# A change to a kernel

A Trainium2 kernel in raw Bass. Each change is traced through the code before it is run; then its result is given, and at the end why.

## The inputs

The reference program's inputs, by name, type and shape:

~~~text
x: float32 [64, 128, 256]
adj: float32 [64, 128, 128]
L0_gnn_Wv: float32 [256, 256]
L0_gnn_bv: float32 [256]
L0_gnn_aw: float32 [512, 1]
L0_gnn_ab: float32 [1]
L0_gnn_Wk: float32 [3, 256, 256]
L0_gnn_bk: float32 [3, 256]
L1_gnn_Wp: float32 [8, 256, 32]
L1_gnn_bp: float32 [8, 32]
L1_gnn_C: float32 [8, 32, 32]
L2_gnn_W_qk: float32 [128, 256]
L2_gnn_W_v: float32 [256, 256]
L3_gnn_W1: float32 [256, 256]
L3_gnn_b1: float32 [256]
L3_gnn_W2: float32 [256, 256]
L3_gnn_b2: float32 [256]
L3_gnn_W3: float32 [256, 256]
L3_gnn_b3: float32 [256]
~~~

## The kernel

This version passes the check below. Parts that the changes do not touch are left out, as marked.

~~~python
from contextlib import ExitStack
import concourse.bass as bass
from concourse import mybir
F32 = mybir.dt.float32
F32R = mybir.dt.float32r
ALU = mybir.AluOpType
ACT = mybir.ActivationFunctionType
AX_X = mybir.AxisListType.X
P = 128
B = 64
D = 256
C = D // P
G = 4
GROUPS = B // G
PAIRS = G // 2
H = 8
DH = D // H
QH = P // DH
E = 64
QK = 2 * E
EPS = 1e-5
TINY = 1e-12
SLOPE = 0.2
W_Y2, Y2W = 0, D + 2
W_Z = W_Y2 + C * Y2W
W_H = W_Z + C * D
W_P = W_H + C * D
W_QKV, QKVW = W_P + C * D, D + QK
W_S1 = W_QKV + C * QKVW
W_END = W_S1 + C * D
class Turn:
    def __init__(self, engine, group):
        self.engine, self.group, self.known = engine, group, {}
    def wait(self, semaphore, each, k=None):
        k = each if k is None else k
        if isinstance(self.group, int):
            value = self.group * each + k
            if value > 0:
                self.engine.wait_ge(semaphore, value)
            return
        if (each, k) not in self.known:
            self.known[each, k] = self.engine.snap(self.group * each + k)
        self.engine.wait_ge(semaphore, self.known[each, k])
def build(nc, x, xT, aT, wraw, wvT, awc, bvc, ab, bk, bpc, cT, b1c, b2c, w23, b3, out):
    with ExitStack() as ctx:
        def sb(name, shape, dt=F32):
            return ctx.enter_context(nc.sbuf_tensor(name, shape, dt))
        def sem(name):
            return ctx.enter_context(nc.semaphore(name))
# ... lines 50 to 57 left out
        z_const = sb("z_const", [P, 1])
        bk_row = sb("bk_row", [1, 3, D])
        row_raw = sb("row_raw", [1, D])
        row = sb("row", [2, D], F32R)
# ... lines 62 to 68 left out
        ident = sb("ident", [P, P])
        ones = sb("ones", [P, P])
        ones_r = sb("ones_r", [2, P], F32R)
# ... lines 72 to 76 left out
        xa_hi = sb("xa_hi", [P, C, G, P], F32R)
        xa_lo = sb("xa_lo", [P, C, G, P], F32R)
        adj_a = sb("adj_a", [P, G, P])
        y2 = sb("y2", [P, G, Y2W])
        zsum = sb("zsum", [P, G, P])
        zrelu = sb("zrelu", [P, G, P])
        zexp = sb("zexp", [P, G, P])
        alpha = sb("alpha", [P, G, P])
        rsum = sb("rsum", [P, G])
        rrec = sb("rrec", [P, G])
        trans = sb("trans", [P, G, P])
        zed = sb("zed", [P, G, D])
        ya = sb("ya", [P, G, D])
        x1 = sb("x1", [P, G, D])
# ... lines 91 to 94 left out
        xc_t = sb("xc_t", [P, C, G, P])
        attn = sb("attn", [P, PAIRS, QH, C, 2, P])
        x2 = sb("x2", [P, G, D])
        x2_kept = sb("x2_kept", [P, G, D])
        x3 = sb("x3", [P, G, D])
        adj_b = sb("adj_b", [P, G, P])
        x2_hi = sb("x2_hi", [P, C, G, P], F32R)
# ... lines 102 to 104 left out
        wsum = sb("wsum", [P, G])
        wmax = sb("wmax", [G, 1])
        wbias = sb("wbias", [G, 1])
        wexp = sb("wexp", [G, P])
        wden = sb("wden", [G, 1])
        wrec = sb("wrec", [G, 1])
        wnorm = sb("wnorm", [G, P])
        wcol = sb("wcol", [P, G])
        yb = sb("yb", [P, G, D])
        x3b = sb("x3b", [P, G, D])
        x3_hi = sb("x3_hi", [P, C, G, P], F32R)
# ... lines 116 to 125 left out
        ve = [sb(f"ve{n}", [P, G]) for n in range(4)]
        rs = [sb(f"rs{n}", [P, G]) for n in range(4)]
        ps = ctx.enter_context(nc.psum_tensor("ps", [P, 8, 512], F32))
        def bank(n):
            return ps[:, n, :]
        def half(n, j):
            return ps[:, n, j * D:(j + 1) * D]
        def quarter(n, b):
            return ps[:, n, b * P:(b + 1) * P]
        w_loaded = sem("w_loaded")
        c_zeroed = sem("c_zeroed")
        c_loaded = sem("c_loaded")
        consts = sem("consts")
        ident_ready = sem("ident_ready")
        seed_ready = sem("seed_ready")
        wva_mm = sem("wva_mm")
        wva_sb = sem("wva_sb")
        zb_sb = sem("zb_sb")
        z_const_ready = sem("z_const_ready")
# ... lines 145 to 159 left out
        si_mm = sem("si_mm")
        zsum_ready = sem("zsum_ready")
        zrelu_ready = sem("zrelu_ready")
        zexp_ready = sem("zexp_ready")
        alpha_ready = sem("alpha_ready")
        rsum_mm = sem("rsum_mm")
        rsum_ready = sem("rsum_ready")
        rrec_ready = sem("rrec_ready")
        rt_mm = sem("rt_mm")
        trans_ready = sem("trans_ready")
        xw0_mm = sem("xw0_mm")
        zed_mm = sem("zed_mm")
        zed_ready = sem("zed_ready")
        h_mm = sem("h_mm")
        x1t_mm = sem("x1t_mm")
        x1_hi_ready = sem("x1_hi_ready")
        x1_lo_ready = sem("x1_lo_ready")
# ... lines 177 to 183 left out
        score_ready = sem("score_ready")
        attn_ready = sem("attn_ready")
        xh_mm = sem("xh_mm")
        x2t_mm = sem("x2t_mm")
        x2_hi_ready = sem("x2_hi_ready")
        x2_lo_ready = sem("x2_lo_ready")
        x2_kept_ready = sem("x2_kept_ready")
# ... lines 191 to 193 left out
        qak_ready = sem("qak_ready")
# ... lines 195 to 202 left out
        wcol_ready = sem("wcol_ready")
        x3b_ready = sem("x3b_ready")
        x3t_mm = sem("x3t_mm")
# ... lines 206 to 218 left out
        y_ready = [sem(f"ln{n}_in_ready") for n in range(4)]
# ... lines 220 to 222 left out
        rs_ready = [sem(f"ln{n}_rs_ready") for n in range(4)]
        x_ready = [sem(f"ln{n}_out_ready") for n in range(4)]
        plain_loads = [(w_raw[:, 0:W_Y2 + C * Y2W].rearrange("p (c w) -> p c w", c=C)[:, :, 0:D],
                        wraw[:, 0:C * D].rearrange("p (c w) -> p c w", c=C)),
# ... lines 227 to 230 left out
        W_LOADS = 16 * len(plain_loads)
        CONSTS = 5
# ... lines 233 to 236 left out
        def _(sp):
            for dst, src in plain_loads:
                sp.dma_start(dst, src).then_inc(w_loaded, 16)
            sp.wait_ge(c_zeroed, 1)
            for h in range(H):
                r = DH * (h % QH)
                sp.dma_start(c_t[r:r + DH, h // QH, r:r + DH], cT[h]).then_inc(c_loaded, 16)
            sp.wait_ge(row_lo_ready, 1)
            sp.dma_start(row[1:2].bitcast(F32), row_lo[:].bitcast(F32)).then_inc(row_moved, 16)
            def load_xt(g):
                t = Turn(sp, g)
                t.wait(xa_lo_ready, 1, 0)
                sp.dma_start(xa_t[:], xT[g]).then_inc(xt_loaded, 16)
            def load_x(g):
                t = Turn(sp, g)
                t.wait(y_ready[0], 2, 0)
                sp.dma_start(xa[:], x_dram[g]).then_inc(x_loaded, 16)
            def load_adj_a(g):
                t = Turn(sp, g)
                t.wait(score_ready, 4, 0)
                sp.dma_start(adj_a[:], aT[g]).then_inc(adj_a_loaded, 16)
            def load_adj_b(g):
                t = Turn(sp, g)
                t.wait(o_mm, 2, 0)
                sp.dma_start(adj_b[:], aT[g]).then_inc(adj_b_loaded, 16)
            def store(g):
                t = Turn(sp, g)
                t.wait(x_ready[3], 1)
                sp.dma_start(out_dram[g], x4[:]).then_inc(stored, 16)
            def body(g, more=True, b=True, c=True):
                if more:
                    load_xt(g + 1)
                    load_x(g + 1)
                if c:
                    store(g - 2)
                if b:
                    load_adj_b(g - 1)
                if more:
                    load_adj_a(g + 1)
            load_xt(0)
            load_x(0)
            load_adj_a(0)
            body(0, b=False, c=False)
            body(1, c=False)
            body(2)
            with sp.Fori(3, GROUPS - 1) as g:
# ... lines 283 to 288 left out
        def _(pe):
            def product(dst, left, right, start, stop):
                pe.matmul(dst, left[1], right[0], start=start, stop=False, skip_group_check=True)
                pe.matmul(dst, left[0], right[1], start=False, stop=False, skip_group_check=True)
                return pe.matmul(dst, left[0], right[0], start=False, stop=stop, skip_group_check=True)
            def weights(at, width, c):
                a = at + c * width
                return w_hi[:, a:a + width], w_lo[:, a:a + width]
            def split(hi, lo, c, b):
                return hi[:, c, b, :], lo[:, c, b, :]
            def rows_times(dst, hi, lo, b, at, width, start, stop):
                for c in range(C):
                    mm = product(dst, split(hi, lo, c, b), weights(at, width, c),
                                 start and c == 0, stop and c == C - 1)
                return mm
            def turn_rows(src, first, done):
                for c in range(C):
                    for b in range(G):
                        mm = pe.transpose(quarter(first + c, b), src[:, b, c * P:(c + 1) * P], ident[:])
                    mm.then_inc(done, 1)
            def a_y2(t, p):
                t.wait(xa_hi_ready, 1)
                t.wait(xa_lo_ready, 1)
                t.wait(y_ready[1], 2, 0)
                for b in (2 * p, 2 * p + 1):
                    mm = rows_times(ps[:, b, 0:Y2W], xa_hi, xa_lo, b, W_Y2, Y2W, True, True)
                mm.then_inc(y2_mm, 1)
            def a_xw1(t, b):
                t.wait(y2_ready, 2)
                rows_times(half(2 + b // 2, b % 2), xa_hi, xa_lo, b, W_Z, D, b % 2 == 0, False)
            def a_si(t):
                t.wait(y2_ready, 2)
                for b in range(G):
                    mm = pe.transpose(quarter(0, b), y2[:, b, D + 1:D + 2].broadcast_to([P, P]), ident[:])
                mm.then_inc(si_mm, 1)
            def a_rsum(t):
                t.wait(alpha_ready, 1)
                for b in range(G):
                    mm = pe.matmul(ps[:, 1, b:b + 1], alpha[:, b, :], ones[:, 0:1], start=True, stop=True)
                mm.then_inc(rsum_mm, 1)
            def a_rt(t):
                t.wait(rrec_ready, 1)
                for b in range(G):
                    mm = pe.transpose(quarter(1, b), rrec[:, b:b + 1].broadcast_to([P, P]), ident[:])
                mm.then_inc(rt_mm, 1)
            def a_xw0(t, p):
                if p == 0:
                    t.wait(zsum_ready, 1)
                else:
                    t.wait(trans_ready, 1)
                for j in range(2):
                    pe.matmul(half(p, j), ones_r[:], row[:], start=(j == 0), stop=False, skip_group_check=True)
                    mm = rows_times(half(p, j), xa_hi, xa_lo, 2 * p + j, W_H, D, False, False)
                if p:
                    mm.then_inc(xw0_mm, 1)
            def a_ty2(t):
                t.wait(trans_ready, 1)
                for b in range(G):
                    mm = pe.matmul(half(2 + b // 2, b % 2), trans[:, b, :], y2[:, b, 0:D],
                                   start=False, stop=True, skip_group_check=True)
                    if b % 2:
                        mm.then_inc(zed_mm, 1)
            def a_tz(t):
                for p in range(PAIRS):
                    t.wait(zed_ready, 2, p + 1)
                    for j in range(2):
                        b = 2 * p + j
                        mm = pe.matmul(half(p, j), trans[:, b, :], zed[:, b, :],
                                       start=False, stop=True, skip_group_check=True)
                    mm.then_inc(h_mm, 1)
            def a_x1t(t):
                t.wait(x_ready[0], 1)
                turn_rows(x1, 2, x1t_mm)
            def a_xpt(t):
                t.wait(x1_hi_ready, 2)
                t.wait(x1_lo_ready, 2)
                for m in range(C):
                    for c in range(C):
                        w = W_P + c * D + m * P
                        mm = product(bank(m), (w_hi[:, w:w + P], w_lo[:, w:w + P]),
                                     (x1_hi[:, c], x1_lo[:, c]), c == 0, c == C - 1)
                    mm.then_inc(xpt_mm, 1)
            def a_xp(t):
                t.wait(xpt_ready, 2)
                for b in range(G):
                    for c in range(C):
                        mm = pe.transpose(ps[:, 2 + b // 2, (b % 2) * D + c * P:][:, 0:P],
                                          xp_t[:, c, b, :], ident[:])
                    if b % 2:
                        mm.then_inc(xp_mm, 1)
            def a_xct(t):
                t.wait(xpt_ready, 2)
                for c in range(C):
                    pe.matmul(bank(c), c_t[:, c, :], xp_t[:, c], start=True, stop=True).then_inc(xct_mm, 1)
            def a_scores(t, p, k):
                if p == 0:
                    t.wait(xct_ready, 2)
                    t.wait(xp_ready, 2)
                else:
                    t.wait(score_ready, 4, k + 1)
                for c in range(C):
                    for j in range(2):
                        for q in (2 * k, 2 * k + 1):
                            rows_q = slice(DH * q, DH * q + DH)
                            mm = pe.matmul(ps[:, q, (2 * c + j) * P:(2 * c + j + 1) * P],
                                           xp_t[rows_q, c, 2 * p + j, :], xc_t[rows_q, c, 2 * p + j, :],
                                           start=True, stop=True)
                mm.then_inc(score_mm, 1)
            def a_xh(t, b):
                p, j = b // 2, b % 2
                t.wait(attn_ready, 4, 2 * p + 2)
                if b == 0:
                    t.wait(score_ready, 4)
                for h in range(H):
                    mm = pe.matmul(ps[:, p, j * D + h * DH:j * D + (h + 1) * DH],
                                   attn[:, p, h % QH, h // QH, j, :],
                                   xp[:, b, h * DH:(h + 1) * DH], start=True, stop=True)
                if j:
                    mm.then_inc(xh_mm, 1)
            def b_x2t(t, bank_free):
                t.wait(x_ready[1], 1)
                if bank_free:
                    bank_free.wait(h2_ready, 2)
                turn_rows(x2, 4, x2t_mm)
            def b_qkv(t, b, bank_free):
                t.wait(x2_hi_ready, 2)
                t.wait(x2_lo_ready, 2)
                if b >= 2 and bank_free:
                    bank_free.wait(y_ready[3], 2)
                rows_times(ps[:, 4 + b, 0:QKVW], x2_hi, x2_lo, b, W_QKV, QKVW, True, True).then_inc(qkv_mm, 1)
            def c_ak(t):
                t.wait(qk_ready, 1)
                t.wait(adj_b_loaded, 16)
                for b in range(G):
                    mm = pe.matmul(ps[:, 4 + b, QKVW:QKVW + E], adj_b[:, b, :], qk[:, b, E:QK],
                                   start=True, stop=True)
                mm.then_inc(ak_mm, 1)
            def c_wt(t):
                t.wait(wsum_ready, 1)
                pe.matmul(ps[0:G, 4, D:D + P], wsum[:], ident[:], start=True, stop=True).then_inc(wt_mm, 1)
            def c_wcol(t):
                t.wait(wnorm_ready, 1)
                pe.matmul(ps[:, 5, D:D + G], wnorm[:], ident[0:G, 0:G], start=True, stop=True)\
                  .then_inc(wcol_mm, 1)
            def c_x3t(t):
                t.wait(x_ready[2], 1)
                turn_rows(x3, 4, x3t_mm)
            def c_s1(t):
                for c in range(C):
                    t.wait(x3_hi_ready, 2, c + 1)
                    t.wait(x3_lo_ready, 2, c + 1)
                    for b in range(G):
                        mm = product(half(6 + b // 2, b % 2), split(x3_hi, x3_lo, c, b), weights(W_S1, D, c),
                                     c == 0 and b % 2 == 0, c == C - 1)
                        if c == C - 1 and b % 2:
                            mm.then_inc(s1_mm, 1)
            def gcn_turn(t, s, s_ready, done):
                for p in range(PAIRS):
                    t.wait(s_ready, 2, p + 1)
                    for c in range(C):
                        for b in (2 * p, 2 * p + 1):
                            mm = pe.matmul(quarter(4 + c, b), s[:, b, c * P:(c + 1) * P], adj_b[:, b, :],
                                           start=True, stop=True)
                        if p == PAIRS - 1:
                            mm.then_inc(done, 1)
            def c_s2(t):
                for c in range(C):
                    t.wait(h1_ready, 2, c + 1)
                    for b in range(G):
                        mm = pe.matmul(half(6 + b // 2, b % 2), h1_t[:, c, b, :], w_23[:, 0, c, :],
                                       start=(c == 0 and b % 2 == 0), stop=(c == C - 1), skip_group_check=True)
                        if c == C - 1 and b % 2:
                            mm.then_inc(s2_mm, 1)
            def c_s3(t, b):
                t.wait(h2_ready, 2)
                for c in range(C):
                    mm = pe.matmul(half(6 + b // 2, b % 2), h2_t[:, c, b, :], w_23[:, 1, c, :],
                                   start=(c == 0), stop=(c == C - 1))
                if b % 2:
                    mm.then_inc(s3_mm, 1)
            def c_out(t, p):
                t.wait(s3_ready, 2, p + 1)
                for b in (2 * p, 2 * p + 1):
                    mm = pe.matmul(half(6 + p, b % 2), adj_b[:, b, :], s3[:, b, :], start=True, stop=True)
                mm.then_inc(o_mm, 1)
            pe.wait_ge(w_loaded, W_LOADS)
            for m in range(C):
                for c in range(C):
                    mm = pe.matmul(ps[:, 0, 2 * m:2 * m + 2], wv_t[:, c, m * P:(m + 1) * P], aw_c[:, :, c],
                                   start=(c == 0), stop=(c == C - 1))
            for c in range(C):
                mm = pe.matmul(ps[:, 1, 0:2], bv_c[:, c:c + 1].broadcast_to([P, P]), aw_c[:, :, c],
                               start=(c == 0), stop=(c == C - 1))
            mm.then_inc(wva_mm, 1)
            pe.wait_ge(w_hi_ready, 2)
            pe.wait_ge(w_lo_ready, 2)
            pe.wait_ge(consts, CONSTS)
            pe.wait_ge(ident_ready, 1)
            pe.wait_ge(row_moved, 16)
            pe.wait_ge(c_loaded, 16 * H)
            def body(g, a=True, b=True, c=True):
                a, b, c = (Turn(pe, g - n) if on else None for n, on in enumerate((a, b, c)))
                if a:
                    a_y2(a, 0)
                if c:
                    c_ak(c)
                if a:
                    a_y2(a, 1)
                if c:
                    c_wt(c)
                if a:
                    a_si(a)
                    a_xw1(a, 0)
                    a_xw1(a, 1)
                if c:
                    c_wcol(c)
                if a:
                    a_xw0(a, 0)
                    a_xw1(a, 2)
                    a_rsum(a)
                    a_xw1(a, 3)
                    a_rt(a)
                    a_xw0(a, 1)
                    a_ty2(a)
                if c:
                    c_x3t(c)
                if a:
                    a_tz(a)
                if c:
                    c_s1(c)
                    gcn_turn(c, s1, s1_ready, h1_mm)
                if a:
                    a_x1t(a)
                if c:
                    c_s2(c)
                if a:
                    a_xpt(a)
                if c:
                    gcn_turn(c, s2, s2_ready, h2_mm)
                if a:
                    a_xct(a)
                    a_xp(a)
                if b:
                    b_x2t(b, c)
                for n in range(4):
                    if a:
                        a_scores(a, n // 2, n % 2)
                    if c:
                        c_s3(c, n)
                if a:
                    a_xh(a, 0)
# ... lines 540 to 563 left out
        def _(act):
# ... lines 565 to 570 left out
            act.wait_ge(row_sum, 2)
            act.activation(row[0:1], row_raw[:], copy).then_inc(row_hi_ready, 1)
            def hi_part(dst, src_bank, mm, ready, t):
                for c in range(C):
                    t.wait(mm, 2, c + 1)
                    act.activation(dst[:, c], bank(src_bank + c), copy).then_inc(ready, 1)
            def out_of_psum(dst, src_bank, mm, ready, t):
                for p in range(PAIRS):
                    t.wait(mm, 2, p + 1)
                    act.activation(dst[:, 2 * p:2 * p + 2, :], bank(src_bank + p), copy).then_inc(ready, 1)
            def relu_of(dst, bias, mm, ready, t):
                for c in range(C):
                    t.wait(mm, 2, c + 1)
                    act.activation(dst[:, c], bank(4 + c), ACT.Relu, bias=bias[:, c:c + 1]).then_inc(ready, 1)
            def tanh(t, p, k):
                q = slice(2 * k, 2 * k + 2)
                t.wait(score_ready, 4, 2 * p + k + 1)
                act.activation(attn[:, p, q], attn[:, p, q], ACT.Tanh).then_inc(attn_ready, 1)
            def psum_pair(dst, src_bank, mm, ready, t, p):
                t.wait(mm, 2, p + 1)
                act.activation(dst[:, 2 * p:2 * p + 2, :], bank(src_bank + p), copy).then_inc(ready, 1)
            def body(g, a=True, b=True, c=True):
                a, b, c = (Turn(act, g - n) if on else None for n, on in enumerate((a, b, c)))
                if a:
                    for p in range(PAIRS):
                        a.wait(y2_mm, 2, p + 1)
                        act.activation(y2[:, 2 * p:2 * p + 2, :], ps[:, 2 * p:2 * p + 2, 0:Y2W], copy)\
                           .then_inc(y2_ready, 1)
                if c:
                    c.wait(wbias_ready, 1)
                    act.activation(wexp[:], ps[0:G, 4, D:D + P], exp, bias=wbias[:], scale=E ** -0.5,
                                   accum_out=wden[:]).then_inc(wexp_ready, 1)
                if a:
                    a.wait(zrelu_ready, 1)
                    act.activation(zexp[:], zrelu[:], exp).then_inc(zexp_ready, 1)
                    out_of_psum(zed, 2, zed_mm, zed_ready, a)
                if c:
                    hi_part(x3_hi, 4, x3t_mm, x3_hi_ready, c)
                    out_of_psum(s1, 6, s1_mm, s1_ready, c)
                    relu_of(h1_t, b1_c, h1_mm, h1_ready, c)
                if a:
                    hi_part(x1_hi, 2, x1t_mm, x1_hi_ready, a)
                if c:
                    out_of_psum(s2, 6, s2_mm, s2_ready, c)
                if a:
                    for m in range(C):
                        a.wait(xpt_mm, 2, m + 1)
                        act.activation(xp_t[:, m], bank(m), ident_f, bias=bp_c[:, m:m + 1])\
                           .then_inc(xpt_ready, 1)
                if c:
                    relu_of(h2_t, b2_c, h2_mm, h2_ready, c)
                if a:
                    for m in range(C):
                        a.wait(xct_mm, 2, m + 1)
                        act.activation(xc_t[:, m], bank(m), copy).then_inc(xct_ready, 1)
                if b:
                    hi_part(x2_hi, 4, x2t_mm, x2_hi_ready, b)
                    b.wait(y_ready[2], 2, 0)
                    act.activation(x2_kept[:], x2[:], copy).then_inc(x2_kept_ready, 1)
                if a:
                    tanh(a, 0, 0)
                    tanh(a, 0, 1)
                if c:
                    psum_pair(s3, 6, s3_mm, s3_ready, c, 0)
                if a:
                    tanh(a, 1, 0)
                if c:
                    psum_pair(s3, 6, s3_mm, s3_ready, c, 1)
                if a:
                    tanh(a, 1, 1)
                if b:
                    b.wait(qkv_mm, 4)
                    act.activation(qk[:], ps[:, 4:8, D:QKVW], copy).then_inc(qk_ready, 1)
            body(0, b=False, c=False)
            body(1, c=False)
# ... lines 646 to 651 left out
        def _(dve):
            dve.wait_ge(wva_mm, 1)
            for m in range(C):
                a = W_Y2 + m * Y2W + D
                cp = dve.tensor_copy(w_raw[:, a:a + 2], ps[:, 0, 2 * m:2 * m + 2])
            cp.then_inc(wva_sb, 1)
            dve.tensor_copy(z_bias[:], ps[:, 1, 0:2]).then_inc(zb_sb, 1)
            dve.tensor_tensor(row_raw[:], bk_row[:, 0, :], bk_row[:, 1, :], ALU.add).then_inc(row_sum, 1)
            dve.wait_ge(zb_sb, 1)
            dve.scalar_tensor_tensor(z_const[:], z_bias[:, 0:1], ab_c[:, 0:1], z_bias[:, 1:2],
                                     ALU.add, ALU.add).then_inc(z_const_ready, 1)
            dve.wait_ge(row_sum, 1)
            dve.tensor_tensor(row_raw[:], row_raw[:], bk_row[:, 2, :], ALU.add).then_inc(row_sum, 1)
            dve.wait_ge(w_hi_ready, 2)
            dve.tensor_tensor(w_lo[:], w_raw[:], w_hi[:].bitcast(F32), ALU.subtract).then_inc(w_lo_ready, 2)
            dve.wait_ge(row_hi_ready, 1)
            dve.tensor_tensor(row_lo[:], row_raw[:], row[0:1].bitcast(F32), ALU.subtract)\
               .then_inc(row_lo_ready, 1)
            dve.wait_ge(z_const_ready, 1)
            def lo_part(dst, hi, src_bank, hi_ready, ready, t):
                for c in range(C):
                    t.wait(hi_ready, 2, c + 1)
                    dve.tensor_tensor(dst[:, c], bank(src_bank + c), hi[:, c].bitcast(F32), ALU.subtract)\
                       .then_inc(ready, 1)
            def norm_stats(n, y, t):
                t.wait(y_ready[n], 2)
                for b in range(G):
                    op = dve.bn_stats(st[n][:, b, :], y[:, b, :])
                op.then_inc(st_ready[n], 1)
                t.wait(st_ready[n], 1)
                dve.memset(anchor[:, n:n + 1], 0.0)
                for b in range(G):
                    op = dve.bn_aggr(mv[n][:, b, :], st[n][:, b, :])
                op.then_inc(mv_ready[n], 1)
                t.wait(mv_ready[n], 1)
                dve.tensor_scalar(ve[n][:], mv[n][:, :, 1], EPS, None, ALU.add).then_inc(ve_ready[n], 1)
            def norm_rows(n, y, dst, t):
                t.wait(rs_ready[n], 1)
                for b in range(G):
                    op = dve.tensor_scalar(dst[:, b, :], y[:, b, :], mv[n][:, b, 0:1], rs[n][:, b:b + 1],
                                           ALU.subtract, ALU.mult)
                op.then_inc(x_ready[n], 1)
            def sum_relu(n, dst, mm, x_in, t, p):
                t.wait(mm, 2, p + 1)
                pair = slice(2 * p, 2 * p + 2)
                dve.scalar_tensor_tensor(dst[:, pair, :], bank(p), 0.0, x_in[:, pair, :],
                                         ALU.max, ALU.add).then_inc(y_ready[n], 1)
            def scores(t, p, k):
                t.wait(score_mm, 4, 2 * p + k + 1)
                pair = adj_a[:, 2 * p:2 * p + 2, :].rearrange("p b n -> p (b n)")
                dve.tensor_tensor(
                    attn[:, p, 2 * k:2 * k + 2].rearrange("p q c b n -> p (q c) (b n)"),
                    ps[:, 2 * k:2 * k + 2, :].rearrange("p q (c m) -> p (q c) m", c=C),
                    pair.unsqueeze(1).broadcast_to([P, 2 * C, 2 * P]), ALU.mult).then_inc(score_ready, 1)
            def body(g, a=True, b=True, c=True):
                a, b, c = (Turn(dve, g - n) if on else None for n, on in enumerate((a, b, c)))
                if c:
                    c.wait(ak_mm, 1)
                    dve.tensor_tensor(qak[:], qk[:, :, 0:E], ps[:, 4:8, QKVW:QKVW + E], ALU.mult)\
                       .then_inc(qak_ready, 1)
                    c.wait(qak_ready, 1)
                    dve.reduce_sum(wsum[:], qak[:], AX_X).then_inc(wsum_ready, 1)
                    c.wait(wt_mm, 1)
                    dve.reduce_max(wmax[:], ps[0:G, 4, D:D + P], AX_X).then_inc(wmax_ready, 1)
                    c.wait(wmax_ready, 1)
                    dve.tensor_scalar(wbias[:], wmax[:], -E ** -0.5, None, ALU.mult).then_inc(wbias_ready, 1)
                if a:
                    a.wait(si_mm, 1)
                    dve.scalar_tensor_tensor(zsum[:], bank(0).rearrange("p (b n) -> p b n", b=G), z_const[:, 0:1],
                                             y2[:, :, D:D + 1].broadcast_to([P, G, P]),
                                             ALU.add, ALU.add).then_inc(zsum_ready, 1)
                if c:
                    c.wait(wexp_ready, 1)
                    dve.reciprocal(wrec[:], wden[:]).then_inc(wrec_ready, 1)
                    c.wait(wrec_ready, 1)
                    dve.tensor_scalar(wnorm[:], wexp[:], wrec[:, 0:1], None, ALU.mult).then_inc(wnorm_ready, 1)
                if a:
                    a.wait(zsum_ready, 1)
                    dve.scalar_tensor_tensor(zrelu[:], zsum[:], SLOPE, zsum[:], ALU.mult, ALU.max)\
                       .then_inc(zrelu_ready, 1)
                if c:
                    c.wait(wcol_mm, 1)
                    dve.tensor_copy(wcol[:], ps[:, 5, D:D + G]).then_inc(wcol_ready, 1)
                    c.wait(x2_kept_ready, 1)
                    c.wait(wcol_ready, 1)
                    for i in range(G):
                        op = dve.scalar_tensor_tensor(yb[:, i, :], ps[:, 4 + i, 0:D], wcol[:, i:i + 1],
                                                      x2_kept[:, i, :], ALU.mult, ALU.add)
                        if i % 2:
                            op.then_inc(y_ready[2], 1)
                    norm_stats(2, yb, c)
                if a:
                    a.wait(rsum_mm, 1)
                    dve.tensor_scalar(rsum[:], ps[:, 1, 0:G], TINY, None, ALU.add).then_inc(rsum_ready, 1)
                    a.wait(rsum_ready, 1)
                    dve.reciprocal(rrec[:], rsum[:]).then_inc(rrec_ready, 1)
                    a.wait(rt_mm, 1)
                    dve.tensor_tensor(trans[:], alpha[:], bank(1).rearrange("p (b n) -> p b n", b=G), ALU.mult)\
                       .then_inc(trans_ready, 1)
                if c:
                    norm_rows(2, yb, x3, c)
                    lo_part(x3_lo, x3_hi, 4, x3_hi_ready, x3_lo_ready, c)
                if a:
                    a.wait(x_loaded, 16)
                    sum_relu(0, ya, h_mm, xa, a, 0)
                    sum_relu(0, ya, h_mm, xa, a, 1)
                    norm_stats(0, ya, a)
                    norm_rows(0, ya, x1, a)
                    lo_part(x1_lo, x1_hi, 2, x1_hi_ready, x1_lo_ready, a)
                    for p in range(PAIRS):
                        a.wait(xp_mm, 2, p + 1)
                        dve.tensor_copy(xp[:, 2 * p:2 * p + 2, :], bank(2 + p)).then_inc(xp_ready, 1)
                if b:
                    lo_part(x2_lo, x2_hi, 4, x2_hi_ready, x2_lo_ready, b)
# ... lines 766 to 768 left out
                if c:
                    c.wait(x3b_ready, 1)
                    for p in range(PAIRS):
                        c.wait(o_mm, 2, p + 1)
                        pair = slice(2 * p, 2 * p + 2)
                        dve.tensor_tensor(yo[:, pair, :], bank(6 + p), x3b[:, pair, :], ALU.add)\
                           .then_inc(y_ready[3], 1)
                    norm_stats(3, yo, c)
                if a:
                    sum_relu(1, ya, xh_mm, x1, a, 0)
                    sum_relu(1, ya, xh_mm, x1, a, 1)
                    norm_stats(1, ya, a)
                if c:
                    c.wait(stored, 16, 0)
                    norm_rows(3, yo, x4, c)
                if a:
                    if b:
                        b.wait(x2_kept_ready, 1)
                    norm_rows(1, ya, x2, a)
            body(0, b=False, c=False)
            body(1, c=False)
# ... lines 790 to 795 left out
        def _(pool):
            pool.memset(c_t[:], 0.0).then_inc(c_zeroed, 1)
            pool.memset(act_seed[:], 0.0).then_inc(seed_ready, 1)
            pool.memset(ident[:], 0.0).then_inc(consts, 1)
            pool.memset(ones[:], 1.0).then_inc(consts, 1)
            pool.memset(neg_half[:], -0.5).then_inc(consts, 1)
            pool.wait_ge(consts, 3)
            pool.affine_select(out=ident[:], in_=ident[:], compare_op=ALU.not_equal, fill=1.0, base=0,
                               pattern=[[-1, P]], channel_multiplier=1).then_inc(ident_ready, 1)
            pool.tensor_copy(ones_r[:], ones[0:2, :]).then_inc(consts, 2)
            def split_x(g):
                t = Turn(pool, g)
                t.wait(xw0_mm, 1, 0)
                t.wait(xt_loaded, 16)
                one = ones[:, 0:1].unsqueeze(1).unsqueeze(1).broadcast_to([P, C, G, P])
                pool.tensor_tensor(xa_hi[:], xa_t[:], one, ALU.mult).then_inc(xa_hi_ready, 1)
                t.wait(xa_hi_ready, 1)
                pool.tensor_tensor(xa_lo[:], xa_t[:], xa_hi[:].bitcast(F32), ALU.subtract)\
                    .then_inc(xa_lo_ready, 1)
            def a_alpha(t):
                t.wait(adj_a_loaded, 16)
                t.wait(zexp_ready, 1)
                pool.tensor_tensor(alpha[:], adj_a[:], zexp[:], ALU.mult).then_inc(alpha_ready, 1)
            def c_bias(t):
                t.wait(x_ready[2], 1)
                b3_all = b3_rows[:].unsqueeze(1).broadcast_to([P, G, D])
                pool.tensor_tensor(x3b[:], x3[:], b3_all, ALU.add).then_inc(x3b_ready, 1)
            def norm_scale(n, t):
                t.wait(ve_ready[n], 1)
                pool.tensor_tensor(rs[n][:], ve[n][:], neg_half[:], ALU.pow).then_inc(rs_ready[n], 1)
            def body(g, a=True, c=True, more=True):
                a, c = Turn(pool, g) if a else None, Turn(pool, g - 2) if c else None
                if a:
                    a_alpha(a)
                if c:
                    norm_scale(2, c)
                if a:
                    norm_scale(0, a)
                if c:
                    c_bias(c)
                if more:
                    split_x(g + 1)
                if c:
                    norm_scale(3, c)
                if a:
                    norm_scale(1, a)
# ... lines 842 to 851 left out
_OUT = (B, P, D)
def kernel(x, adj, L0_gnn_Wv, L0_gnn_bv, L0_gnn_aw, L0_gnn_ab, L0_gnn_Wk, L0_gnn_bk, L1_gnn_Wp, L1_gnn_bp,
# ... lines 854 to 857 left out
    def lay(a, shape, order):
        return np.ascontiguousarray(np.asarray(a).reshape(shape).transpose(order))
    def chunks(w):
        w = np.asarray(w)
        return lay(w, (C, P, w.shape[1]), (1, 0, 2))
# ... lines 863 to 884 left out
    args = [nc.dram_tensor(f"in_{n}", a.shape, mybir.dt.from_np(a.dtype), kind="ExternalInput").ap()
            for n, a in arrays.items()]
    args.append(nc.dram_tensor("out", _OUT, F32, kind="ExternalOutput").ap())
# ... lines 888 to 891 left out
~~~

## The check

Each version is built for the chip and then run in the instruction-level simulator with its race detector on. The run must end, and the outputs must be finite and agree with the reference within bounds. A version can fail by a data race, a semaphore race, a deadlock, NaN or inf, wrong values, a read of memory that it has not written, or a refusal by the build. The simulator fills memory that was never written with NaN and refuses most reads of bytes that still belong to an earlier tile.

## Change 1, to the kernel above

~~~diff
--- before.py
+++ after.py
@@ -261,16 +261,16 @@
                 sp.dma_start(adj_b[:], aT[g]).then_inc(adj_b_loaded, 16)
             def store(g):
                 t = Turn(sp, g)
-                t.wait(x_ready[3], 1)
+                t.wait(x_ready[3], 2)
                 sp.dma_start(out_dram[g], x4[:]).then_inc(stored, 16)
             def body(g, more=True, b=True, c=True):
                 if more:
                     load_xt(g + 1)
                     load_x(g + 1)
-                if c:
-                    store(g - 2)
                 if b:
                     load_adj_b(g - 1)
+                if c:
+                    store(g - 2)
                 if more:
                     load_adj_a(g + 1)
             load_xt(0)
@@ -301,11 +301,14 @@
                     mm = product(dst, split(hi, lo, c, b), weights(at, width, c),
                                  start and c == 0, stop and c == C - 1)
                 return mm
-            def turn_rows(src, first, done):
-                for c in range(C):
-                    for b in range(G):
-                        mm = pe.transpose(quarter(first + c, b), src[:, b, c * P:(c + 1) * P], ident[:])
-                    mm.then_inc(done, 1)
+            def turn_rows(t, src, n, first, done):
+                for p in range(PAIRS):
+                    t.wait(x_ready[n], 2, p + 1)
+                    for c in range(C):
+                        for b in (2 * p, 2 * p + 1):
+                            mm = pe.transpose(quarter(first + c, b), src[:, b, c * P:(c + 1) * P], ident[:])
+                        if p == PAIRS - 1:
+                            mm.then_inc(done, 1)
             def a_y2(t, p):
                 t.wait(xa_hi_ready, 1)
                 t.wait(xa_lo_ready, 1)
@@ -331,15 +334,14 @@
                 for b in range(G):
                     mm = pe.transpose(quarter(1, b), rrec[:, b:b + 1].broadcast_to([P, P]), ident[:])
                 mm.then_inc(rt_mm, 1)
-            def a_xw0(t, p):
-                if p == 0:
-                    t.wait(zsum_ready, 1)
-                else:
+            def a_xw0(t, b):
+                t.wait(zsum_ready, 1)
+                if b == 2:
                     t.wait(trans_ready, 1)
-                for j in range(2):
-                    pe.matmul(half(p, j), ones_r[:], row[:], start=(j == 0), stop=False, skip_group_check=True)
-                    mm = rows_times(half(p, j), xa_hi, xa_lo, 2 * p + j, W_H, D, False, False)
-                if p:
+                dst = half(b // 2, b % 2)
+                pe.matmul(dst, ones_r[:], row[:], start=(b % 2 == 0), stop=False, skip_group_check=True)
+                mm = rows_times(dst, xa_hi, xa_lo, b, W_H, D, False, False)
+                if b == G - 1:
                     mm.then_inc(xw0_mm, 1)
             def a_ty2(t):
                 t.wait(trans_ready, 1)
@@ -357,8 +359,7 @@
                                        start=False, stop=True, skip_group_check=True)
                     mm.then_inc(h_mm, 1)
             def a_x1t(t):
-                t.wait(x_ready[0], 1)
-                turn_rows(x1, 2, x1t_mm)
+                turn_rows(t, x1, 0, 2, x1t_mm)
             def a_xpt(t):
                 t.wait(x1_hi_ready, 2)
                 t.wait(x1_lo_ready, 2)
@@ -398,7 +399,7 @@
                 p, j = b // 2, b % 2
                 t.wait(attn_ready, 4, 2 * p + 2)
                 if b == 0:
-                    t.wait(score_ready, 4)
+                    t.wait(score_ready, 4, 3)
                 for h in range(H):
                     mm = pe.matmul(ps[:, p, j * D + h * DH:j * D + (h + 1) * DH],
                                    attn[:, p, h % QH, h // QH, j, :],
@@ -406,10 +407,9 @@
                 if j:
                     mm.then_inc(xh_mm, 1)
             def b_x2t(t, bank_free):
-                t.wait(x_ready[1], 1)
                 if bank_free:
                     bank_free.wait(h2_ready, 2)
-                turn_rows(x2, 4, x2t_mm)
+                turn_rows(t, x2, 1, 4, x2t_mm)
             def b_qkv(t, b, bank_free):
                 t.wait(x2_hi_ready, 2)
                 t.wait(x2_lo_ready, 2)
@@ -431,8 +431,7 @@
                 pe.matmul(ps[:, 5, D:D + G], wnorm[:], ident[0:G, 0:G], start=True, stop=True)\
                   .then_inc(wcol_mm, 1)
             def c_x3t(t):
-                t.wait(x_ready[2], 1)
-                turn_rows(x3, 4, x3t_mm)
+                turn_rows(t, x3, 2, 4, x3t_mm)
             def c_s1(t):
                 for c in range(C):
                     t.wait(x3_hi_ready, 2, c + 1)
@@ -490,26 +489,28 @@
                 a, b, c = (Turn(pe, g - n) if on else None for n, on in enumerate((a, b, c)))
                 if a:
                     a_y2(a, 0)
+                    a_y2(a, 1)
                 if c:
                     c_ak(c)
-                if a:
-                    a_y2(a, 1)
-                if c:
-                    c_wt(c)
                 if a:
                     a_si(a)
                     a_xw1(a, 0)
+                if c:
+                    c_wt(c)
+                if a:
                     a_xw1(a, 1)
+                    a_xw1(a, 2)
+                    a_xw1(a, 3)
                 if c:
                     c_wcol(c)
                 if a:
+                    a_rsum(a)
                     a_xw0(a, 0)
-                    a_xw1(a, 2)
-                    a_rsum(a)
-                    a_xw1(a, 3)
                     a_rt(a)
                     a_xw0(a, 1)
                     a_ty2(a)
+                    a_xw0(a, 2)
+                    a_xw0(a, 3)
                 if c:
                     c_x3t(c)
                 if a:
@@ -526,8 +527,8 @@
                 if c:
                     gcn_turn(c, s2, s2_ready, h2_mm)
                 if a:
+                    a_xp(a)
                     a_xct(a)
-                    a_xp(a)
                 if b:
                     b_x2t(b, c)
                 for n in range(4):
@@ -690,7 +691,8 @@
                 for b in range(G):
                     op = dve.tensor_scalar(dst[:, b, :], y[:, b, :], mv[n][:, b, 0:1], rs[n][:, b:b + 1],
                                            ALU.subtract, ALU.mult)
-                op.then_inc(x_ready[n], 1)
+                    if b % 2:
+                        op.then_inc(x_ready[n], 1)
             def sum_relu(n, dst, mm, x_in, t, p):
                 t.wait(mm, 2, p + 1)
                 pair = slice(2 * p, 2 * p + 2)
@@ -703,6 +705,11 @@
                     attn[:, p, 2 * k:2 * k + 2].rearrange("p q c b n -> p (q c) (b n)"),
                     ps[:, 2 * k:2 * k + 2, :].rearrange("p q (c m) -> p (q c) m", c=C),
                     pair.unsqueeze(1).broadcast_to([P, 2 * C, 2 * P]), ALU.mult).then_inc(score_ready, 1)
+            def weigh(t, p):
+                for b in (2 * p, 2 * p + 1):
+                    op = dve.scalar_tensor_tensor(yb[:, b, :], ps[:, 4 + b, 0:D], wcol[:, b:b + 1],
+                                                  x2_kept[:, b, :], ALU.mult, ALU.add)
+                op.then_inc(y_ready[2], 1)
             def body(g, a=True, b=True, c=True):
                 a, b, c = (Turn(dve, g - n) if on else None for n, on in enumerate((a, b, c)))
                 if c:
@@ -711,43 +718,40 @@
                        .then_inc(qak_ready, 1)
                     c.wait(qak_ready, 1)
                     dve.reduce_sum(wsum[:], qak[:], AX_X).then_inc(wsum_ready, 1)
+                if a:
+                    a.wait(si_mm, 1)
+                    dve.scalar_tensor_tensor(zsum[:], bank(0).rearrange("p (b n) -> p b n", b=G), z_const[:, 0:1],
+                                             y2[:, :, D:D + 1].broadcast_to([P, G, P]),
+                                             ALU.add, ALU.add).then_inc(zsum_ready, 1)
+                    a.wait(zsum_ready, 1)
+                    dve.scalar_tensor_tensor(zrelu[:], zsum[:], SLOPE, zsum[:], ALU.mult, ALU.max)\
+                       .then_inc(zrelu_ready, 1)
+                if c:
                     c.wait(wt_mm, 1)
                     dve.reduce_max(wmax[:], ps[0:G, 4, D:D + P], AX_X).then_inc(wmax_ready, 1)
                     c.wait(wmax_ready, 1)
                     dve.tensor_scalar(wbias[:], wmax[:], -E ** -0.5, None, ALU.mult).then_inc(wbias_ready, 1)
-                if a:
-                    a.wait(si_mm, 1)
-                    dve.scalar_tensor_tensor(zsum[:], bank(0).rearrange("p (b n) -> p b n", b=G), z_const[:, 0:1],
-                                             y2[:, :, D:D + 1].broadcast_to([P, G, P]),
-                                             ALU.add, ALU.add).then_inc(zsum_ready, 1)
-                if c:
                     c.wait(wexp_ready, 1)
                     dve.reciprocal(wrec[:], wden[:]).then_inc(wrec_ready, 1)
                     c.wait(wrec_ready, 1)
                     dve.tensor_scalar(wnorm[:], wexp[:], wrec[:, 0:1], None, ALU.mult).then_inc(wnorm_ready, 1)
-                if a:
-                    a.wait(zsum_ready, 1)
-                    dve.scalar_tensor_tensor(zrelu[:], zsum[:], SLOPE, zsum[:], ALU.mult, ALU.max)\
-                       .then_inc(zrelu_ready, 1)
-                if c:
                     c.wait(wcol_mm, 1)
                     dve.tensor_copy(wcol[:], ps[:, 5, D:D + G]).then_inc(wcol_ready, 1)
-                    c.wait(x2_kept_ready, 1)
-                    c.wait(wcol_ready, 1)
-                    for i in range(G):
-                        op = dve.scalar_tensor_tensor(yb[:, i, :], ps[:, 4 + i, 0:D], wcol[:, i:i + 1],
-                                                      x2_kept[:, i, :], ALU.mult, ALU.add)
-                        if i % 2:
-                            op.then_inc(y_ready[2], 1)
-                    norm_stats(2, yb, c)
                 if a:
                     a.wait(rsum_mm, 1)
                     dve.tensor_scalar(rsum[:], ps[:, 1, 0:G], TINY, None, ALU.add).then_inc(rsum_ready, 1)
                     a.wait(rsum_ready, 1)
                     dve.reciprocal(rrec[:], rsum[:]).then_inc(rrec_ready, 1)
+                if c:
+                    c.wait(x2_kept_ready, 1)
+                    c.wait(wcol_ready, 1)
+                    weigh(c, 0)
+                if a:
                     a.wait(rt_mm, 1)
-                    dve.tensor_tensor(trans[:], alpha[:], bank(1).rearrange("p (b n) -> p b n", b=G), ALU.mult)\
-                       .then_inc(trans_ready, 1)
+                    dve.tensor_tensor(trans[:], alpha[:], bank(1).rearrange("p (b n) -> p b n", b=G), ALU.mult).then_inc(trans_ready, 1)
+                if c:
+                    weigh(c, 1)
+                    norm_stats(2, yb, c)
                 if c:
                     norm_rows(2, yb, x3, c)
                     lo_part(x3_lo, x3_hi, 4, x3_hi_ready, x3_lo_ready, c)
@@ -817,7 +821,7 @@
                 t.wait(zexp_ready, 1)
                 pool.tensor_tensor(alpha[:], adj_a[:], zexp[:], ALU.mult).then_inc(alpha_ready, 1)
             def c_bias(t):
-                t.wait(x_ready[2], 1)
+                t.wait(x_ready[2], 2)
                 b3_all = b3_rows[:].unsqueeze(1).broadcast_to([P, G, D])
                 pool.tensor_tensor(x3b[:], x3[:], b3_all, ALU.add).then_inc(x3b_ready, 1)
             def norm_scale(n, t):
~~~

### Trace

1. Hunks in order:
 - SP: `store` waits x_ready[3] with each=2; load_adj_b now precedes store.
 - PE `turn_rows`: pair by pair, two x_ready[n] waits; `done` rises only in the last pair (banks 2,3 or 4,5).
 - `a_xw0`: per b, banks 0 and 1; xw0_mm at b=3.
 - `a_x1t`, `b_x2t`, `c_x3t`: new signature.
 - `a_xh`: score_ready wait 4 becomes 3.
 - PE body: reordered; `a_xp` before `a_xct`.
 - DVE `norm_rows`: two x_ready increments; `weigh` new; zsum/zrelu earlier; weigh(0) before trans.
 - Pool `c_bias`: x_ready[2] with each=2.

2. x_ready counts. `if b % 2: op.then_inc(x_ready[n], 1)` gives 2 per group. Printed waiters: store (2,2), turn_rows (2, p+1), c_bias (2,2). For group 0 store waits 2, for group 5 it waits 12, for the last group 32; all match. Could an old each=1 waiter survive? None is printed: ACT reads x2 for x2_kept behind x2t_mm, and DVE reads x1 in sum_relu(1) behind xh_mm. The left-out PE, DVE and loop lines cannot be inspected. The first increment sits on b=1; b=0 precedes it on VectorE, which the Trainium skill's PSUM page calls strict FIFO.

3. turn_rows early start. Pair 0 needs x_ready 2g+1 and writes quarters 0,1 of both banks.
 - x1, banks 2,3: last read by ACT's zed copies, and `t.wait(zed_ready, 2, p + 1)` in a_tz is passed beforehand.
 - x3, banks 4,5: last read by `weigh`; `norm_stats` waits y_ready[2] at 2 before any x3 row is made. The ACT read of bank 4 (wexp) is before wexp_ready, which DVE waited for.
 - x2: banks 4,5 are freed by `bank_free.wait(h2_ready, 2)`, still there; at g=1 c is None and nothing has used them.
 The done count: p=1,c=0 gives 1, when bank first+0 holds all four quarters; p=1,c=1 gives 2. ACT's hi_part waits c+1, so it reads bank first+0 while PE writes first+1, a different bank. Can DVE be on these banks during pair 1? Its x rows come from SBUF `y`, not PSUM, and lo_part reads bank first+c only behind hi_ready c+1, when PE has finished that bank. Closed.

4. x buffers being rewritten. x2 of the next group is written after `b.wait(x2_kept_ready, 1)`, which follows both x2t_mm counts, hence all transposes. x1 and x3 are rewritten a body later; x1's transposes lie behind x1t_mm, and x3's behind x3t_mm, and c_bias behind x3b_ready. No gap.

5. a_xw0 per b. b=0: half(0,0), start=True, clears bank 0's bits after `t.wait(zsum_ready, 1)`, DVE's read of the si transposes. b=1: half(0,1), start=False, so it overwrites where bits are clear. Between them a_rt writes only bank 1, and by the PSUM page first_mm clears just its own bank. b=2: half(1,0), start=True, behind `t.wait(trans_ready, 1)`, DVE's read of bank 1. b=3: half(1,1). a_tz then adds to all four. a_ty2 between touches banks 2,3, whose a_xw1 groups (start at b=0 and 2) nothing else disturbs. Sums are whole.

6. xw0_mm at b=3 releases split_x(g+1), which overwrites xa_hi/xa_lo. PE reads these in a_y2, a_xw1, a_xw0; b=3 is now the last of them, and the tensor engine page states that matmuls end in program order. Closed.

7. a_rsum on bank 1 before a_xw0(0). Bank 1's earlier reader is ACT's y2 copy, covered by `t.wait(y2_ready, 2)` in a_si. a_rt waits rrec_ready, after DVE's rsum read. Good.

8. a_xh with score_ready 3. Score order is (0,0),(0,1),(1,0),(1,1), as PE's waits require; DVE's calls fall in the omitted lines. Banks: k=0 uses 0,1; k=1 uses 2,3. xh for b=0,1 writes bank 0, last read by (1,0), count 3. The outstanding (1,1) reads banks 2,3 and writes attn[:, 1, 2:4], while xh reads attn[:, 0]. For b=2, `t.wait(attn_ready, 4, 2 * p + 2)` demands 4, which implies score_ready 4. The next a_y2 on banks 2,3 comes after that. Does xh need xp? `xp_ready` was waited in scores. Closed by the bank arithmetic.

9. a_xp before a_xct. a_xp writes banks 2,3: x1 readers are done by x1_hi/x1_lo waits in a_xpt. a_xct writes 0,1 after xpt_ready 2. DVE and ACT consume independently; scores wait for both.

10. Deadlock walk, middle body g=5.
 - PE: y2(0), y2(1), ak, si, xw1(0), wt, xw1(1..3), wcol, rsum, xw0(0), rt, xw0(1), ty2, xw0(2), xw0(3), x3t.
 - DVE: qak/wsum (ak), zsum/zrelu (si), wmax/wbias (wt), wrec/wnorm (wexp), wcol, rsum/rrec, weigh(0), trans (rt), weigh(1), norms.
 - ACT: y2 copies, wexp (wbias), zexp (zrelu), zed.
 - Pool: alpha (zexp), then scale 2.
 Does wcol stall rsum? wnorm needs wexp, which needs wbias, which needs wt: all ahead. alpha needs zexp behind wexp: reachable. weigh(0) waits x2_kept_ready from the former body's ACT. x3t needs rs2 from Pool, after alpha. Every wait points backwards. With c off (g=0,1) the a chain alone is the same; with a off only c remains.

11. Banks 4–7 in the new order: c_ak fills columns 384–447 after qk_ready; c_wt writes bank 4 after wsum, hence after qak's read; c_wcol writes bank 5 after wnorm, hence after wexp. weigh reads columns 0–255 later, with PE then in banks 0–3. y_ready[2] rises once per weigh, so 2, which norm_stats and ACT's x2_kept guard expect.

12. SP order. At g, load_adj_b(g-1) waits o_mm 2(g-1), meaning c_out of group g-2, the last reader of adj_b. store(g-2) follows, needing x_ready[3] of the same body. Neither needs the other backwards, and load_adj_a still comes after both. DVE's `stored` wait is for the former group. No cycle.

13. Operands of `weigh` equal the removed loop's; the transposes are the same slices. New snapped values amount to keys such as (4,3) and (2,1), growth of one or two; the register limit is not stated in the Trainium skill.

14. Weighing: no fault follows from the printed lines. The riskiest new access is xh on bank 0 while DVE still has score tile (1,1) open; `t.wait(score_ready, 4, 3)` is enough, as that tile is in banks 2,3. Next is the early transpose pair, closed by zed_ready, h2_ready and y_ready[2]. The forecast is that the version passes, with residual doubt about the left-out lines.

Verdict before the run: it passes the check (chance of passing: 90 in 100).

### Result

The version passed the check.

## Why change 1 passed

A near version failed with a data race:

~~~text
PsumBankConflict: PSUM bank conflict (core 0): PE WRITE(ps) and the earlier DVE READ(ps) both use PSUM bank 4, partitions 0-31, and nothing orders them: the earlier instruction is DVE instruction #112 and engine PE is only synchronized with DVE instructions through #111.
[cut]
~~~

From that version to this one (the hunks that bear on the fault; 2 others are left out):

~~~diff
--- before.py
+++ after.py
@@ -133,6 +133,4 @@
         def quarter(n, b):
             return ps[:, n, b * P:(b + 1) * P]
-        RT = ps[:, 4:8, QKVW:QKVW + P]
-        RSUM = ps[:, 7, QKVW:QKVW + G]
         w_loaded = sem("w_loaded")
         c_zeroed = sem("c_zeroed")
@@ -327,18 +325,18 @@
                     mm = pe.transpose(quarter(0, b), y2[:, b, D + 1:D + 2].broadcast_to([P, P]), ident[:])
                 mm.then_inc(si_mm, 1)
-            def a_rsum(t, free):
-                if free:
-                    free.wait(qak_ready, 1)
+            def a_rsum(t):
                 t.wait(alpha_ready, 1)
                 for b in range(G):
-                    mm = pe.matmul(RSUM[:, b:b + 1], alpha[:, b, :], ones[:, 0:1], start=True, stop=True)
+                    mm = pe.matmul(ps[:, 1, b:b + 1], alpha[:, b, :], ones[:, 0:1], start=True, stop=True)
                 mm.then_inc(rsum_mm, 1)
             def a_rt(t):
                 t.wait(rrec_ready, 1)
                 for b in range(G):
-                    mm = pe.transpose(RT[:, b, :], rrec[:, b:b + 1].broadcast_to([P, P]), ident[:])
+                    mm = pe.transpose(quarter(1, b), rrec[:, b:b + 1].broadcast_to([P, P]), ident[:])
                 mm.then_inc(rt_mm, 1)
             def a_xw0(t, b):
                 t.wait(zsum_ready, 1)
+                if b == 2:
+                    t.wait(trans_ready, 1)
                 dst = half(b // 2, b % 2)
                 pe.matmul(dst, ones_r[:], row[:], start=(b % 2 == 0), stop=False, skip_group_check=True)
@@ -751,5 +749,5 @@
                 if a:
                     a.wait(rt_mm, 1)
-                    dve.tensor_tensor(trans[:], alpha[:], RT, ALU.mult).then_inc(trans_ready, 1)
+                    dve.tensor_tensor(trans[:], alpha[:], bank(1).rearrange("p (b n) -> p b n", b=G), ALU.mult).then_inc(trans_ready, 1)
                 if c:
                     weigh(c, 1)
~~~

The easiest place to break is DVE's new order. `weigh(c, 0)` now stands between the rrec reciprocal and the `rt_mm` wait, and it reads `ps[:, 4 + b, 0:D]`, which is banks 4 and 5. PE's `a_rt` waits only for `t.wait(rrec_ready, 1)`, so nothing holds it behind `weigh`. The version stays right because `a_rt` writes `quarter(1, b)`, in bank 1. DVE's last read there, into `rsum`, precedes rrec. The `trans` read of bank 1 is then covered by `if b == 2: t.wait(trans_ready, 1)` before `a_xw0` restarts that bank.

The near version put the transposes in `RT = ps[:, 4:8, QKVW:QKVW + P]`, banks 4 to 7. Its first transpose writes bank 4 with PE synchronized only through rrec. The message fits: PE knows DVE through #111, and the unordered read of bank 4 is #112. Counted from the printed code, with four score instructions a group, #111 is the reciprocal of `body(2)` and #112 the first instruction of its `weigh(c, 0)`; the message itself does not name the pair.

Columns 0–255 and 384–511 are disjoint, but that does not help. The message counts a bank conflict, and the PSUM page of the Trainium skill states that two engines on one bank and quadrant collide whatever the address.

On a chip. No chip run of this version is shown, and a pass in the simulator leaves that open.

The trace in hindsight. The forecast was right. Steps 7 and 11 decided it: step 7 keeps `a_rsum` and `a_rt` on bank 1, with `a_rt` behind rrec, and step 11 has PE "in banks 0–3" while `weigh` reads the later banks. Step 5 adds the `trans_ready` wait before bank 1 restarts. One side remark is false, without effect on the verdict. Step 10's "with a off only c remains" leaves out the b stage, which for the last group must run in a body without a, and which at g=1 runs beside a. Step 3's account of DVE during pair 1 does not hold for x2, whose rows were finished in the former body. Step 14 ranked `a_xh` as the riskiest access; the near run points instead to `a_rt` beside `weigh`, a pairing the trace closed only through bank numbers. Step 2 (other x_ready waiters) and step 8 (DVE's score calls) rested partly on left-out lines; the pass settles both for the check, and also the register doubt of step 13 for this build.

To carry over. When DVE work that reads PSUM is moved between a semaphore increment and the next wait, check which banks PE may write once that increment has released it, comparing banks and quadrants and not columns.
